# A change to a kernel

A Trainium2 kernel in raw Bass. Each change is traced through the code before it is run; then its result is given, and at the end why.

## The inputs

From the reference program:

~~~python
kernel_name = 'mk_hybrid_d1_jaxref_r4_37da21'
~~~

The reference program's inputs, by name, type and shape:

~~~text
L0_attn_a_x: float32 [2, 2048, 256]
L0_attn_a_Wqkv: float32 [256, 192]
L0_attn_a_Wout: float32 [64, 256]
L0_attn_a_bout: float32 [256]
L0_attn_b_Wq: float32 [256, 256]
L0_attn_b_bq: float32 [256]
L0_attn_b_Wk: float32 [256, 256]
L0_attn_b_bk: float32 [256]
L0_attn_b_Wv: float32 [256, 256]
L0_attn_b_bv: float32 [256]
L0_attn_b_Wo: float32 [256, 256]
L0_attn_b_bo: float32 [256]
L0_ffn_ln_gamma: float32 [256]
L0_ffn_ln_beta: float32 [256]
L0_ffn_abel_w: float32 [256, 256]
L0_ffn_abel_b: float32 [256]
L0_ffn_moe_gate_w: float32 [256, 8]
L0_ffn_moe_gate_b: float32 [8]
L0_ffn_ew1: float32 [8, 256, 512]
L0_ffn_eb1: float32 [8, 512]
L0_ffn_ew2: float32 [8, 512, 256]
L0_ffn_eb2: float32 [8, 256]
L0_ffn_gens: float32 [3, 256, 256]
L0_ffn_gc_w: float32 [512, 1]
L0_ffn_gc_b: float32 [1]
~~~

## The kernel

This version passes the check below. Parts that the changes do not touch are left out, as marked.

~~~python
from contextlib import ExitStack
import concourse.bass as bass
from concourse import mybir
F32, BF16, I32 = mybir.dt.float32, mybir.dt.bfloat16, mybir.dt.int32
ACT, ALU, AX = mybir.ActivationFunctionType, mybir.AluOpType, mybir.AxisListType
P = 128
EPS = 1e-5
BANK = 512
LOWEST = -3.0e38
def build(nc, d, out):
    B, N, C = d["L0_attn_a_x"].shape
    HD = d["L0_attn_a_Wout"].shape[0]
    E, _, H = d["L0_ffn_ew1"].shape
    NROT = d["L0_ffn_gens"].shape[0]
    HEADS = 8
    DH = HD // HEADS
    T = B * N
    NT = T // P
    BT = N // P
    KC = C // P
    HC = H // P
    GT = BANK // P
    NG = NT // GT
    SLOTS = 2 * T // P + E - 1
    REGION = T + P
    CW = C + 2
    WORK = 7176
    ROUTE = 672
    QROW = 32
    ctx = ExitStack()
    with ctx:
        def sb(name, shape, dt=F32):
            return ctx.enter_context(nc.sbuf_tensor(name, shape, dt))
        taken = []
        def sem(name):
            taken.append(nc.alloc_semaphore(name))
            return taken[-1]
        def release(first):
            nc.clear_and_free_semaphores(taken[first:])
            del taken[first:]
            nc.all_engine_barrier()
# ... lines 42 to 68 left out
        zero = sb("zero", [P, CW])
# ... lines 70 to 74 left out
        bank = ctx.enter_context(nc.psum_tensor("bank", [P, 8, BANK], F32))
        xg = nc.dram_tensor("slots_in", (E * REGION + P, CW), F32).ap()
        yg = nc.dram_tensor("results", (2 * T + 2 * P, CW), F32).ap()
        x_in = sem("x_in")
        class Arena:
            def __init__(self, flat):
                self.flat, self.at = flat, 0
# ... lines 82 to 96 left out
        def flat(t):
            return t[:].rearrange("p a b -> p (a b)")
        wqkv = flat(ab)[:, NT * C - KC * 3 * HD:].rearrange("p (c n) -> p c n", c=KC)
        R = flat(xh)[:, 0:KC * C].rearrange("p (c j) -> p c j", c=KC)
        def cols(view, bc):
            return view.unsqueeze(len(view.shape)).to_broadcast(list(view.shape) + [bc])
        def psum(b, n=1):
            return bank[:, b:b + n, :].rearrange("p a b -> p (a b)")
        def copy(eng, o, i, scale=1.0):
            return eng.activation(o, i, ACT.Copy, scale=scale)
        def weights():
# ... lines 108 to 110 left out
            A = a.take(NROT, KC, C)
            AT = a.take(NROT, KC, C)
            X = a.take(NROT, KC, C)
# ... lines 114 to 140 left out
            w_small, w_ew, w_gens, w_proj = sem("w_small"), sem("w_ew"), sem("w_gens"), sem("w_proj")
            zero_ok, zeroed = sem("zero_ok"), sem("blank_tile")
            consts, iotas, order = sem("consts"), sem("iotas"), sem("pool_order")
            bsel_ok, beta_mm, row_ok = sem("bsel_ok"), sem("beta_mm"), sem("row_ok")
            dve = sem("dve_order")
            g_mx, g_all, A_ok, AT_ps, AT_ok = sem("g_mx"), sem("g_all"), sem("A_ok"), sem("AT_ps"), sem("AT_ok")
# ... lines 147 to 151 left out
            HORNER = 10
            with nc.Block() as block:
                @block.sync
                def _(sp):
# ... lines 156 to 158 left out
                    small = [
                        (gam, colv("L0_ffn_ln_gamma")), (bet, colv("L0_ffn_ln_beta")),
                        (bqc, colv("L0_attn_b_bq")), (bvc, colv("L0_attn_b_bv")),
                        (abw[:, :, 0:C], chunked("L0_ffn_abel_w")), (abw[:, :, C:], chunked("L0_ffn_moe_gate_w")),
# ... lines 163 to 167 left out
                    for o, i in small:
                        sp.dma_start(o, i, allow_slow_non_contiguous=True).then_inc(w_small, 16)
                    for h in range(2):
                        sp.dma_start(gcw[:, h, :], d["L0_ffn_gc_w"][(1 - h) * C:(2 - h) * C, :].rearrange("n o -> (o n)")
                                     .partition_broadcast(P)).then_inc(w_small, 16)
                    sp.dma_start(gcb[:], d["L0_ffn_gc_b"].partition_broadcast(P)).then_inc(w_small, 16)
                    sp.wait_ge(w_gens, 16)
                    for c in range(KC):
                        sp.dma_start(ew1[:, c, :, :], d["L0_ffn_ew1"][:, c * P:(c + 1) * P, :].rearrange("e p h -> p e h")
                                     ).then_inc(w_ew, 16)
                    for c in range(HC):
                        sp.dma_start(ew2[:, c, :, :], d["L0_ffn_ew2"][:, c * P:(c + 1) * P, :].rearrange("e p h -> p e h")
                                     ).then_inc(w_ew, 16)
                    sp.wait_ge(zero_ok, 2)
                    sp.dma_start(xg[E * REGION:E * REGION + P, :], zero[:]).then_inc(zeroed, 16)
                    sp.wait_ge(zeroed, 16)
                @block.gpsimd
                def _(pool):
                    n = 0
                    def then(ins):
                        nonlocal n
                        n += 1
                        ins.then_inc(order, 1)
                        pool.wait_ge(order, n)
                    def select(t, pattern, base, cm, op, fill):
                        return pool.affine_select(out=t, in_=t, compare_op=op, fill=fill, base=base, pattern=pattern,
                                                  channel_multiplier=cm)
                    then(pool.memset(ident[:], 0.0))
                    select(ident[:], [[-1, P]], 0, 1, ALU.not_equal, 1.0).then_inc(consts, 1)
                    then(pool.memset(eye, 0.0))
                    select(eye, [[P, KC], [-1, C]], 0, 1, ALU.not_equal, 1.0).then_inc(consts, 1)
                    then(pool.memset(identb[:], 0.0))
                    select(identb[:], [[-1, P]], 0, 1, ALU.not_equal, 1.0).then_inc(consts, 1)
                    then(pool.memset(zero[:], 0.0))
                    pool.memset(zero[:, C + 1:], -1.0).then_inc(zero_ok, 1)
                    then(pool.memset(tri[:], 1.0))
                    select(tri[:], [[1, P]], 0, -1, ALU.is_gt, 0.0).then_inc(consts, 1)
# ... lines 205 to 209 left out
                    hm = hmask[:].rearrange("p (h e) -> p h e", h=HEADS)
                    then(pool.memset(hmask[:], 1.0))
                    then(select(hm, [[-DH, HEADS], [0, DH]], 0, 1, ALU.is_ge, 0.0))
                    then(select(hm, [[DH, HEADS], [0, DH]], DH - 1, -1, ALU.is_ge, 0.0))
                    pool.memset(onesb[:], 1.0).then_inc(consts, 1)
                    pool.memset(onesf[:], 1.0).then_inc(consts, 1)
                    pool.memset(mhalf[:], -0.5).then_inc(consts, 1)
                    for t in (eb1p, eb2p, abbp, vbp):
                        pool.memset(t[:], 0.0).then_inc(consts, 1)
                    pool.iota(ki, pattern=[[1, 24]], base=127, channel_multiplier=0).then_inc(iotas, 1)
                    pool.iota(ei, pattern=[[1, E]], base=-E, channel_multiplier=0).then_inc(iotas, 1)
                    pool.iota(bi, pattern=[[REGION, E]], base=0, channel_multiplier=0).then_inc(iotas, 1)
                    pool.iota(ti, pattern=[[P, NT]], base=0, channel_multiplier=0).then_inc(iotas, 1)
                    pool.iota(ri, pattern=[[2 * P, NT]], base=0, channel_multiplier=2).then_inc(iotas, 1)
                    pool.iota(zi, pattern=[[0, 1]], base=2 * T, channel_multiplier=2).then_inc(iotas, 1)
                    pool.iota(ji, pattern=[[1, SLOTS]], base=0, channel_multiplier=0).then_inc(iotas, 1)
                    pool.wait_ge(g_mx, 1)
                    pool.partition_all_reduce(gall, gmx, P, bass.bass_isa.ReduceOp.max).then_inc(g_all, 1)
                @block.vector
                def _(v):
                    n = 0
                    def then(ins):
                        nonlocal n
                        n += 1
                        ins.then_inc(dve, 1)
                        v.wait_ge(dve, n)
                    def parts(o, src, width, rows):
                        r, q = rem[0:rows, 0:width], p2[0:rows, 0:width]
                        then(v.tensor_copy(o[0:rows, :], src))
                        then(v.tensor_tensor(r, src, o[0:rows, :], ALU.subtract))
                        then(v.tensor_copy(q, r))
                        then(v.tensor_copy(o[QROW:QROW + rows, :], q))
                        then(v.tensor_tensor(r, r, q, ALU.subtract))
                        then(v.tensor_copy(o[2 * QROW:2 * QROW + rows, :], r))
                    then(v.memset(bsel, 0.0))
                    v.wait_ge(w_small, 16 * 14)
                    for c in range(KC):
                        last = v.tensor_copy(bsel[:, c, 0:E * E:E + 1], bet[:, c:c + 1].to_broadcast([P, E]))
                    last.then_inc(bsel_ok, 1)
                    v.wait_ge(iotas, 7)
                    then(v.tensor_scalar(thr.bitcast(I32), ki, 23, None, ALU.logical_shift_left))
                    v.tensor_copy(eidx[:], ei)
                    v.tensor_copy(ebase[:], bi)
                    v.tensor_copy(steps[:], ti)
                    v.tensor_copy(token[:], ri)
                    v.wait_ge(zero_ok, 1)
                    v.tensor_copy(zero[:, C:C + 1], zi).then_inc(zero_ok, 1)
                    then(v.tensor_copy(sidx[:], ji))
                    v.wait_ge(w_gens, 16)
                    then(v.tensor_reduce(gsum, gens.rearrange("p m c j -> p (m c) j"), AX.X, ALU.add,
                                         apply_absolute_value=True))
                    v.tensor_reduce(gmx, gsum, AX.X, ALU.max).then_inc(g_mx, 1)
                    v.wait_ge(g_all, 1)
                    then(v.tensor_scalar(cmp, thr, gall, None, ALU.is_lt))
                    then(v.tensor_reduce(sf, cmp, AX.X, ALU.add))
                    then(v.tensor_scalar(sf, sf, 1.0, None, ALU.max))
                    v.tensor_copy(sqi, sf).then_inc(s_ok, 1)
                    then(v.tensor_scalar(scf, sf, -1.0, 127.0, ALU.mult, ALU.add))
                    then(v.tensor_copy(scale.bitcast(I32), scf))
                    then(v.tensor_scalar(scale.bitcast(I32), scale.bitcast(I32), 23, None, ALU.logical_shift_left))
                    for m in range(NROT):
                        v.tensor_scalar(A[:, m], gens[:, m], scale, None, ALU.mult).then_inc(A_ok, 1)
                    v.wait_ge(A_ok, NROT)
                    v.wait_ge(consts, 2)
                    for m in range(NROT):
                        v.scalar_tensor_tensor(X[:, m], A[:, m], 1.0 / HORNER, eye, ALU.mult, ALU.add).then_inc(X_ok, 1)
                    for s, k in enumerate(range(HORNER - 1, 0, -1)):
                        for m in range(NROT):
                            v.wait_ge(horner_ps, NROT * s + m + 1)
                            v.scalar_tensor_tensor(X[:, m], bank[:, m, :].rearrange("p (c j) -> p c j", c=KC), 1.0 / k, eye,
                                                   ALU.mult, ALU.add).then_inc(X_ok, 1)
                    v.wait_ge(s_ok, 1)
                    s = v.value_load(sqi[0:1, 0:1], min_val=1, max_val=24)
                    with v.Fori(0, s) as i:
                        for m in range(NROT):
                            v.wait_ge(sq_Y, i * NROT + (m + 1))
# ... lines 286 to 307 left out
                def _(act):
# ... lines 309 to 311 left out
                    for q in range(4):
                        ts = slice(q * NT // 4, (q + 1) * NT // 4)
                        act.dma_start(xs[:, ts, :], d["L0_attn_a_x"].rearrange("b (n p) c -> p (b n) c", p=P)[:, ts, :]
                                      ).then_inc(x_in, 16)
# ... lines 316 to 340 left out
                def _(pe):
                    def transposed(b, src, m):
                        for kc in range(KC):
                            for ic in range(KC):
                                last = pe.transpose(bank[:, b, kc * C + ic * P:kc * C + (ic + 1) * P],
                                                    src[:, ic, kc * P:(kc + 1) * P], ident[:])
                        return last
                    def product(b, leftT, right):
                        for rc in range(KC):
                            for kc in range(KC):
                                last = pe.matmul(bank[:, b, rc * C:(rc + 1) * C], leftT[:, kc, rc * P:(rc + 1) * P],
                                                 right[:, kc, :], start=(kc == 0), stop=(kc == KC - 1))
                        return last
# ... lines 354 to 380 left out
                    product(7, AT[:, 0], X[:, 2]).then_inc(rot_Y, 1)
                    pe.wait_ge(w_small, 16 * 14)
                    pe.wait_ge(w_ew, 16 * (KC + HC))
                    pe.wait_ge(bsel_ok, 1)
                    for e in range(E):
                        for c in range(KC):
# ... lines 387 to 413 left out
        def after(eng, semaphore, value):
            if not isinstance(value, int) or value >= 1:
                eng.wait_ge(semaphore, value)
        class Norm:
            def __init__(self, name, arena):
                self.st = [arena.take(GT, 6) for _ in range(2)]
                self.sum = [arena.take(GT) for _ in range(2)]
                self.dif, self.m2, self.var = arena.take(GT), arena.take(GT), arena.take(GT)
                self.arg = [arena.take(2, GT) for _ in range(2)]
                self.root = [arena.take(2, GT) for _ in range(2)]
                self.stats_ok, self.sums_ok = sem(name + "_stats"), sem(name + "_sums")
                self.var_ok, self.arg_ok, self.root_ok = sem(name + "_var"), sem(name + "_arg"), sem(name + "_root")
            def statistics(self, v, n, tiles):
                u = n % 2
                st, dif, m2, var = self.st[u], self.dif, self.m2, self.var
                for t in range(GT):
                    v.bn_stats(st[:, t, :], tiles[:, t, :]).then_inc(self.stats_ok, 1)
                v.wait_ge(self.stats_ok, GT * (n + 1))
                v.tensor_tensor(self.sum[u], st[:, :, 1], st[:, :, 4], ALU.add).then_inc(self.sums_ok, 1)
                v.tensor_tensor(dif, st[:, :, 1], st[:, :, 4], ALU.subtract).then_inc(self.sums_ok, 1)
                v.tensor_tensor(m2, st[:, :, 2], st[:, :, 5], ALU.add).then_inc(self.sums_ok, 1)
                v.wait_ge(self.sums_ok, 3 * (n + 1))
                v.scalar_tensor_tensor(dif, dif, 0.25, dif, ALU.mult, ALU.mult).then_inc(self.var_ok, 1)
                v.wait_ge(self.var_ok, 2 * n + 1)
                v.scalar_tensor_tensor(var, m2, 1.0 / C, dif, ALU.mult, ALU.add).then_inc(self.var_ok, 1)
                v.wait_ge(self.var_ok, 2 * n + 2)
                v.tensor_scalar(self.arg[u][:, 0, :], var, EPS, None, ALU.add).then_inc(self.arg_ok, 1)
                v.tensor_scalar(self.arg[u][:, 1, :], var, 1.0 + EPS, EPS * EPS, ALU.mult, ALU.add).then_inc(self.arg_ok, 1)
            def roots(self, pool, n):
                u = n % 2
                pool.wait_ge(self.arg_ok, 2 * (n + 1))
                pool.tensor_tensor(self.root[u].rearrange("p a t -> p (a t)"), self.arg[u].rearrange("p a t -> p (a t)"),
                                   mhalf[:], ALU.pow).then_inc(self.root_ok, 1)
# ... lines 447 to 455 left out
        def context():
# ... lines 457 to 469 left out
            GB = NG // B
            fa = Arena(flat(xh)[:, KC * C:])
            HH = HC // 2
# ... lines 473 to 475 left out
            FY = (3, 7)
            assert 2 * E == 2 * NG
            with nc.Block() as block:
                @block.gpsimd
                def _(pool):
                    pool.memset(work[HD:HD + 1, 0:T], 1.0).then_inc(ones_ok, 1)
                    pool.wait_ge(ones_ok, 1)
                    for g in range(NG):
                        nrm.roots(pool, g)
                @block.vector
                def _(v):
                    v.wait_ge(x_in, 16 * 8)
                    for g in range(NG + 1):
# ... lines 489 to 499 left out
                        if g >= 1:
# ... lines 501 to 504 left out
                            v.wait_ge(kvq_ps, h + 1)
                            v.tensor_reduce(kmax.rearrange("p (t h) -> p t h", t=GT), kps, AX.X, ALU.max).then_inc(kmax_ok, 1)
                            v.wait_ge(kmax_ok, h + 1)
                            after(v, ctx_ps, h - 1)
                            v.tensor_tensor(k4, kps, cols(kmax.rearrange("p (t h) -> p t h", t=GT), DH), ALU.subtract
                                            ).then_inc(ksh_ok, 1)
                            v.wait_ge(kexp_ok, h + 1)
                            v.tensor_reduce(ksum, ks[u], AX.X, ALU.add).then_inc(ksum_ok, 1)
                            v.wait_ge(ksum_ok, 2 * h + 1)
                            v.reciprocal(ksum, ksum).then_inc(ksum_ok, 1)
# ... lines 515 to 521 left out
                    def turn(n):
                        act.wait_ge(fold_T, n + 1)
                        after(act, fold_Y, n - 1)
                        copy(act, ew2T[n % 2].rearrange("p c h -> p (c h)"), bank[:, 2, :]).then_inc(fold_TS, 1)
                    def folded(n):
                        e, hs = half(n)
                        act.wait_ge(fold_Y, n + 1)
                        copy(act, ew2[:, hs, e, :], bank[:, FY[n % 2], :].rearrange("p (h c) -> p h c", h=HH)).then_inc(fold_ok, 1)
# ... lines 530 to 554 left out
                    def turn(n):
                        e, hs = half(n)
                        after(pe, fold_TS, n)
                        for c in range(KC):
                            for h in range(HH):
                                last = pe.transpose(bank[:, 2, (c * HH + h) * P:(c * HH + h + 1) * P],
                                                    ew2[:, hs.start + h, e, c * P:(c + 1) * P], ident[:])
                        last.then_inc(fold_T, 1)
                    def fold(n):
                        pe.wait_ge(fold_TS, n + 1)
                        after(pe, fold_ok, n - 1)
                        for h in range(HH):
                            for c in range(KC):
                                last = pe.matmul(bank[:, FY[n % 2], h * C:(h + 1) * C], ew2T[n % 2][:, c, h * P:(h + 1) * P],
                                                 R[:, c, :], start=(c == 0), stop=(c == KC - 1))
                        last.then_inc(fold_Y, 1)
# ... lines 571 to 612 left out
        def mixture(r):
# ... lines 614 to 635 left out
            RING = 4
# ... lines 637 to 660 left out
            FIRST = 2 * RING - 1
            TURNS = (SLOTS - 1 - FIRST) // RING
            TAIL = FIRST + TURNS * RING
            ranks = bank[:, 4, C + E:C + E + GT * E].rearrange("p (t e) -> p t e", t=GT)
            tiles = lambda g: slice(g * GT, (g + 1) * GT)
            def over_tiles(eng, step, each=None):
                for j in range(FIRST):
                    step(j, j % RING, j // RING)
                with eng.Fori(0, TURNS) as i:
                    for k in range(RING):
                        step(i * RING + (FIRST + k), (FIRST + k) % RING, i + (FIRST + k) // RING)
                    if each:
                        each(i)
                for j in range(TAIL, SLOTS):
                    step(j, j % RING, j // RING)
            def is_last(j):
                return isinstance(j, int) and j == SLOTS - 1
            with nc.Block() as block:
                @block.vector
                def _(v):
                    n = 0
                    def then(ins):
                        nonlocal n
                        n += 1
                        ins.then_inc(dve, 1)
                        v.wait_ge(dve, n)
                    def statistics(g):
                        if r == 0:
                            v.wait_ge(att_ps, g + 1)
                            for h in range(2):
                                x2 = xs[:, g * GT + 2 * h:g * GT + 2 * h + 2, :].rearrange("p t c -> p (t c)")
                                v.tensor_tensor(x2, x2, bank[:, h, :], ALU.add).then_inc(x1_ok, 1)
                            v.wait_ge(x1_ok, 2 * (g + 1))
                        nrm.statistics(v, g, xs[:, tiles(g), :])
                    def normalise(g):
                        u = g % 2
                        v.wait_ge(nrm.root_ok, g + 1)
                        after(v, res_ok, GT * (g - 1))
                        for k in range(2):
                            v.scalar_tensor_tensor(nb[u][:, k, :], nrm.sum[u], -0.5, nrm.root[u][:, k, :], ALU.mult, ALU.mult
                                                   ).then_inc(nb_ok, 1)
                        v.tensor_scalar(c1[u], nrm.root[u][:, 0, :], 1.0, None, ALU.add).then_inc(nb_ok, 1)
                        v.wait_ge(nb_ok, 3 * (g + 1))
                        for t in range(GT):
                            v.tensor_scalar(xh[:, g * GT + t, 0:C], xs[:, g * GT + t, :], nrm.root[u][:, 1, t:t + 1],
                                            nb[u][:, 1, t:t + 1], ALU.mult, ALU.add).then_inc(xh_ok, 1)
                    eb = eidx[:].unsqueeze(1).to_broadcast([P, GT, E])
                    def best(src, m, i, onehot):
                        then(v.tensor_reduce(m, src, AX.X, ALU.max))
                        then(v.tensor_tensor(eq, src, cols(m, E), ALU.is_ge))
                        then(v.tensor_tensor(cand, eq, eb, ALU.mult))
                        then(v.tensor_reduce(i, cand, AX.X, ALU.min))
                        then(v.tensor_tensor(onehot, eb, cols(i, E), ALU.is_equal))
                    def choose(g):
                        logits = lg[g % 2]
                        oh1, oh2 = oh[:, 0, tiles(g), :], oh[:, 1, tiles(g), :]
                        v.wait_ge(lg_ok, g + 1)
                        best(logits, m1, i1, oh1)
                        v.tensor_copy(xh[:, tiles(g), C], token[:, tiles(g)]).then_inc(rows_ok, 1)
                        v.tensor_scalar(xh[:, tiles(g), C + 1], i1, float(E), None, ALU.add).then_inc(rows_ok, 1)
                        then(v.scalar_tensor_tensor(logits, oh1, LOWEST, logits, ALU.mult, ALU.add))
                        best(logits, m2, i2, oh2)
                        v.tensor_tensor(cnt[g % 2], oh1, oh2, ALU.add).then_inc(cnt_ok, 1)
                        v.tensor_tensor(dtop[:, tiles(g)], m2, m1, ALU.subtract).then_inc(d_ok, 1)
                        v.wait_ge(cnt_ok, g + 1)
                        then(v.tensor_reduce(csum, cnt[g % 2].rearrange("p t e -> p e t"), AX.X, ALU.add))
                        v.tensor_tensor(run[(g + 1) % 2], run[g % 2], csum, ALU.add).then_inc(run_ok, 1)
                        v.wait_ge(run_ok, g + 1)
                    def locate(g):
                        v.wait_ge(rank_ps, g + 1)
                        v.tensor_tensor(pos, ranks,
                                        ebase[:].unsqueeze(1).to_broadcast([P, GT, E]), ALU.add).then_inc(pos_ok, 1)
                        v.wait_ge(pos_ok, g + 1)
                        then(v.tensor_tensor(mine, oh[:, :, tiles(g), :], pos.unsqueeze(1).to_broadcast([P, 2, GT, E]), ALU.mult))
                        then(v.tensor_reduce(posf, mine, AX.X, ALU.add))
                        v.tensor_copy(slot[:, :, tiles(g)], posf).then_inc(slot_ok, 1)
                    then(v.memset(run[0], 0.0))
                    statistics(0)
                    for g in range(NG + 2):
                        if g >= 2:
                            choose(g - 2)
                        if g + 1 < NG:
                            statistics(g + 1)
                        if g < NG:
                            normalise(g)
                        if g >= 2:
                            locate(g - 2)
                    then(v.memset(ones, 1.0))
                    v.wait_ge(tot_ps, 1)
                    then(v.tensor_copy(total, bank[:, 6, 0:E]))
                    then(v.tensor_tensor(ends, total, ebase[:], ALU.add))
                    v.tensor_copy(tails, ends).then_inc(tails_ok, 1)
                    then(v.tensor_tensor(cmpn, cols(total, NT), steps[:].unsqueeze(1).to_broadcast([P, E, NT]), ALU.is_gt))
                    then(v.tensor_reduce(ntile, cmpn, AX.X, ALU.add))
                    then(v.tensor_tensor_scan(tincl, ones[:, 0:E], ntile, 0.0, ALU.mult, ALU.add))
                    sx = cols(sidx[:], E - 1)
                    then(v.tensor_tensor(cmpt, sx, tincl[:, 0:E - 1].unsqueeze(1).to_broadcast([P, SLOTS, E - 1]), ALU.is_ge))
                    then(v.tensor_reduce(texpf, cmpt, AX.X, ALU.add))
                    v.tensor_copy(texp, texpf).then_inc(texp_ok, 1)
                    then(v.tensor_tensor(weight, cmpt, ntile[:, 0:E - 1].unsqueeze(1).to_broadcast([P, SLOTS, E - 1]), ALU.mult))
                    then(v.tensor_reduce(row, weight, AX.X, ALU.add))
                    then(v.tensor_tensor(row, sidx[:], row, ALU.subtract))
                    then(v.tensor_scalar(tf, texpf, float(REGION), float(-E * REGION), ALU.mult, ALU.add))
                    then(v.scalar_tensor_tensor(row, row, float(P), tf, ALU.mult, ALU.add))
                    then(v.tensor_scalar(used, sidx[:], tincl[:, E - 1:E], None, ALU.is_lt))
                    then(v.tensor_tensor(row, row, used, ALU.mult))
                    then(v.tensor_scalar(row, row, float(E * REGION), None, ALU.add))
                    v.tensor_copy(trow, row).then_inc(texp_ok, 1)
                    v.wait_ge(ed_ok, 1)
# ... lines 770 to 772 left out
                    def copy_x(j, k, turn):
                        v.wait_ge(xrT_ps, j + 1)
                        after(v, up_ps, j - 1)
                        v.tensor_copy(xrT[k % 2].rearrange("p c n -> p (c n)"), bank[:, k % 2, 0:C]).then_inc(xrT_ok, 1)
                        b = k % RING
                        after(v, y_st, 16 * (j - RING + 1))
                        e = texpf[:, j:j + 1] if isinstance(j, int) else texpf[:, bass.ds(j, 1)]
                        v.scalar_tensor_tensor(back[b], xr[b][:, C + 1:], e, xr[b][:, C:C + 1], ALU.not_equal, ALU.add
                                               ).then_inc(back_ok, 1)
                    def gate_part(j, k):
                        v.wait_ge(y_ok, j + 1)
                        after(v, zy_ok, j)
                        y = yr[k % RING]
                        v.scalar_tensor_tensor(junk, y[:, 0:C], 1.0, gcw[:, 0, :], ALU.mult, ALU.mult,
                                               accum_out=y[:, C:C + 1]).then_inc(zy_ok, 1)
                    def dense_part(t):
                        after(v, zab_ok, t)
                        tile = lambda x: x[:, t:t + 1] if isinstance(t, int) else x[:, bass.ds(t, 1)]
                        v.scalar_tensor_tensor(prod, tile(ab)[:, 0, :], 1.0, gcw[:, 1, :], ALU.mult, ALU.mult,
                                               accum_out=tile(zab)).then_inc(zab_ok, 1)
                    def step(j, k, turn):
                        if not is_last(j):
                            copy_x(j + 1, k + 1, turn)
                        v.wait_ge(hidT_ps, j + 1)
                        after(v, dn_ps, j - 1)
                        v.tensor_copy(hidT[k % 2].rearrange("p c n -> p (c n)"), bank[:, 4 + k % 2, :]).then_inc(hidT_ok, 1)
                        if not isinstance(j, int) or j >= 2:
                            gate_part(j - 2, k - 2)
                        if isinstance(j, int):
                            if j < NT - 2 * TURNS:
                                dense_part(j)
                    v.wait_ge(gelu_ok, NG)
                    copy_x(0, 0, 0)
                    over_tiles(v, step, lambda i: [dense_part(i * 2 + (NT - 2 * TURNS + q)) for q in range(2)])
                    for j in range(SLOTS - 2, SLOTS):
                        gate_part(j, j)
                    v.wait_ge(zab_ok, NT)
                    def small(ins):
                        nonlocal n
                        n += 1
                        ins.then_inc(dve, 1)
                    def large(g, t, dense):
                        if g < 0:
                            return
                        i, q = g * GT + t, res[g % RING]
                        if dense:
                            v.scalar_tensor_tensor(xs[:, i, :], ab[:, i, :], shut[g % 2][:, t:t + 1], xs[:, i, :], ALU.mult, ALU.add
                                                   ).then_inc(xab_ok, 1)
                        else:
                            v.wait_ge(y2_ok, i + 1)
                            v.scalar_tensor_tensor(q[:, t, 0, 0:C], q[:, t, 0, 0:C], gw2[g % 2][:, t, 0:1], q[:, t, 1, 0:C],
                                                   ALU.mult, ALU.add).then_inc(y1_ok, 1)
                    for g in range(NG + 1):
                        u = g % 2
                        if g < NG:
# ... lines 828 to 830 left out
                            v.wait_ge(dve, n)
                            small(v.tensor_reduce(z[u], zz[u], AX.X, ALU.add))
                            large(g - 1, 1, True)
                            v.wait_ge(dve, n)
# ... lines 835 to 859 left out
                            xg_ = xs[:, tiles(g - 1), :]
                            v.tensor_tensor(xg_, xg_, res[(g - 1) % RING][:, :, 0, 0:C], ALU.add).then_inc(x2_ok, 1)
                @block.gpsimd
                def _(pool):
                    nrm.roots(pool, 0)
                    for g in range(NG + 2):
                        if g + 1 < NG:
                            nrm.roots(pool, g + 1)
                        if g >= 2:
                            pool.wait_ge(rows_ok, 2 * (g - 1))
                            pool.wait_ge(slot_ok, g - 1)
                            for t in range((g - 2) * GT, (g - 1) * GT):
                                for k in range(2):
                                    pool.indirect_dma_start(out=xg, out_offset=bass.IndirectOffsetOnAxis(ap=slot[:, k, t:t + 1], axis=0),
                                                            in_=xh[:, t, :], in_offset=None).then_inc(scat, 16)
                    for j in range(SLOTS):
                        pool.wait_ge(zy_ok, j + 1)
                        pool.wait_ge(back_ok, j + 1)
                        after(pool, y_st, 16 * j)
                        pool.indirect_dma_start(out=yg, out_offset=bass.IndirectOffsetOnAxis(ap=back[j % RING], axis=0),
                                                in_=yr[j % RING], in_offset=None).then_inc(y_st, 16)
                @block.sync
                def _(sp):
                    sp.wait_ge(tails_ok, 1)
                    for e in range(E):
                        at = sp.value_load(tails[0:1, e:e + 1], min_val=e * REGION, max_val=e * REGION + T)
                        sp.dma_start(xg[bass.ds(at, P), :], zero[:]).then_inc(padded, 16)
                    sp.wait_ge(texp_ok, 2)
                    sp.wait_ge(padded, 16 * E)
                    sp.wait_ge(scat, 16 * 2 * NT)
                    def fetch(j, k):
                        at = sp.value_load(trow[0:1, j:j + 1] if isinstance(j, int) else trow[0:1, bass.ds(j, 1)],
                                           min_val=0, max_val=E * REGION)
                        sp.dma_start(xr[k % RING], xg[bass.ds(at, P), :]).then_inc(x_ld[k % RING], 16)
                    def step(j, k, turn):
                        if not isinstance(j, int) or j + RING < SLOTS:
                            sp.wait_ge(back_ok, j + 1)
                            fetch(j + RING, k)
                    for j in range(RING):
                        fetch(j, j)
                    over_tiles(sp, step)
                    sp.wait_ge(y_st, 16 * SLOTS)
                    y = yg[0:2 * T, :].rearrange("(t p k) c -> p t (k c)", p=P, k=2)
                    for g in range(NG):
# ... lines 904 to 912 left out
                def _(act):
                    for g in range(NG + 1):
# ... lines 915 to 922 left out
                        if g >= 1:
                            act.wait_ge(ab_ps, g)
                            after(act, cnt_ok, g - 2)
                            copy(act, lg[(g - 1) % 2], bank[:, 4:4 + GT, C:C + E]).then_inc(lg_ok, 1)
                            act.activation(ab[:, tiles(g - 1), :], bank[:, 4:4 + GT, 0:C], ACT.Gelu
                                           ).then_inc(gelu_ok, 1)
                    act.wait_ge(d_ok, NG)
                    act.activation(dtop, dtop, ACT.Exp).then_inc(ed_ok, 1)
                    def copy_y(j, k, turn):
                        act.wait_ge(dn_ps, j + 1)
                        after(act, y_st, 16 * (j - RING + 1))
                        copy(act, yr[k % RING][:, 0:C], bank[:, 6 + k % 2, 0:C]).then_inc(y_ok, 1)
                    def step(j, k, turn):
                        act.wait_ge(up_ps, j + 1)
                        after(act, hidT_ps, j - 1)
                        act.activation(hid[k % 2], bank[:, 2 + k % 2, :], ACT.Gelu).then_inc(hid_ok, 1)
                        if not isinstance(j, int) or j >= 1:
                            copy_y(j - 1, (k - 1) % RING, turn if k >= 1 else turn - 1)
                    over_tiles(act, step)
                    copy_y(SLOTS - 1, (SLOTS - 1) % RING, (SLOTS - 1) // RING)
                    for g in range(NG + 1):
                        if g < NG:
# ... lines 945 to 953 left out
                def _(pe):
                    def attend(g):
                        after(pe, x1_ok, 2 * g)
                        for t in range(GT):
                            last = pe.matmul(bank[:, t // 2, (t % 2) * C:(t % 2 + 1) * C],
                                             qT[:, (g * GT + t) * P:(g * GT + t + 1) * P], ctxm[:, g * B // NG, :],
                                             start=True, stop=True)
                        last.then_inc(att_ps, 1)
                    def dense(g):
                        pe.wait_ge(xT_ok, g + 1)
                        after(pe, gelu_ok, g)
                        after(pe, pos_ok, g)
                        for t in range(GT):
                            o = bank[:, 4 + t, 0:C + E]
                            for c in range(KC):
                                pe.matmul(o, xT[g % 2][:, c, t * P:(t + 1) * P], abw[:, c, :], start=(c == 0), stop=False)
                            last = pe.matmul(o, onesb[0:2 * QROW + 1, :], abbp[:], start=False, stop=True)
                        last.then_inc(ab_ps, 1)
                    def rank(g):
                        pe.wait_ge(cnt_ok, g + 1)
                        pe.wait_ge(gelu_ok, g + 1)
                        o = ranks
                        pe.matmul(o, tri[:], cnt[g % 2], start=True, stop=False, skip_group_check=True)
                        pe.matmul(o, onesb[:], run[g % 2].unsqueeze(1).to_broadcast([P, GT, E]), start=False, stop=False,
                                  skip_group_check=True)
                        for t in range(GT - 1):
                            m = GT - 1 - t
                            last = pe.matmul(o[:, t + 1:, :], onesb[:], cnt[g % 2][:, t:t + 1, :].to_broadcast([P, m, E]),
                                             start=False, stop=(t == GT - 2), skip_group_check=True)
                        last.then_inc(rank_ps, 1)
                    if r == 0:
                        attend(0)
                        attend(1)
                    for g in range(NG + 2):
                        if g >= 2:
                            rank(g - 2)
                        if g < NG:
                            pe.wait_ge(xh_ok, GT * (g + 1))
                            after(pe, xT_ok, g)
                            for c in range(KC):
                                for t in range(GT):
                                    last = pe.transpose(bank[:, 2 + c, t * P:(t + 1) * P], xh[:, g * GT + t, c * P:(c + 1) * P],
                                                        ident[:])
                            last.then_inc(xT_ps, 1)
                        if 1 <= g <= NG:
                            dense(g - 1)
                        if r == 0 and g + 2 < NG:
                            attend(g + 2)
                    pe.wait_ge(run_ok, NG)
                    pe.wait_ge(gelu_ok, NG)
                    pe.matmul(bank[:, 6, 0:E], onesb[:], run[NG % 2], start=True, stop=True).then_inc(tot_ps, 1)
                    pe.wait_ge(texp_ok, 1)
                    def expert(j):
                        return pe.value_load(texp[0:1, j:j + 1] if isinstance(j, int) else texp[0:1, bass.ds(j, 1)],
                                             min_val=0, max_val=E - 1)
                    def turn_x(j, k, turn):
                        pe.wait_ge(x_ld[k % RING], turn * 16 + 16)
                        after(pe, xrT_ok, j - 1)
                        for c in range(KC):
                            last = pe.transpose(bank[:, k % 2, c * P:(c + 1) * P], xr[k % RING][:, c * P:(c + 1) * P], ident[:])
                        last.then_inc(xrT_ps, 1)
                    def up(j, k):
                        e = expert(j)
                        pe.wait_ge(xrT_ok, j + 1)
                        after(pe, hid_ok, j - 1)
                        o = bank[:, 2 + k % 2, :]
                        for c in range(KC):
                            pe.matmul(o, xrT[k % 2][:, c, :], ew1[:, c, bass.ds(e, 1), :], start=(c == 0), stop=False)
                        pe.matmul(o, sel[:, bass.ds(e, 1), :], eb1p[:], start=False, stop=True).then_inc(up_ps, 1)
                    def turn_h(j, k):
                        pe.wait_ge(hid_ok, j + 1)
                        after(pe, hidT_ok, j - 1)
                        for c in range(HC):
                            last = pe.transpose(bank[:, 4 + k % 2, c * P:(c + 1) * P], hid[k % 2][:, c * P:(c + 1) * P], ident[:])
                        last.then_inc(hidT_ps, 1)
                    def down(j, k):
                        e = expert(j)
                        pe.wait_ge(hidT_ok, j + 1)
                        after(pe, y_ok, j - 1)
                        o = bank[:, 6 + k % 2, 0:C]
                        for c in range(HC):
                            pe.matmul(o, hidT[k % 2][:, c, :], ew2[:, c, bass.ds(e, 1), :], start=(c == 0), stop=False)
                        pe.matmul(o, sel[:, bass.ds(e, 1), :], eb2p[:], start=False, stop=True).then_inc(dn_ps, 1)
                    def step(j, k, turn):
                        up(j, k)
                        if not is_last(j):
                            turn_x(j + 1, k + 1, turn + (k + 1) // RING)
                        if not isinstance(j, int) or j >= 1:
                            down(j - 1, k - 1)
                        turn_h(j, k)
                    turn_x(0, 0, 0)
                    over_tiles(pe, step)
                    down(SLOTS - 1, SLOTS - 1)
        def attention():
            a = Arena(flat(xh))
# ... lines 1049 to 1062 left out
            GB = NG // B
            chunks = [(b, i, c) for b in range(B) for i in range(BT) for c in range(i // GT + 1)]
            at = {x: n for n, x in enumerate(chunks)}
            def weighed(n):
                return at[(n - 1) // BT, (n - 1) % BT, (n - 1) % BT // GT] + 1 if n >= 1 else 0
            def blocks(i, c):
                return min(GT, i + 1 - c * GT)
            with nc.Block() as block:
                @block.gpsimd
                def _(pool):
                    for g in range(NG):
                        nrm.roots(pool, g)
                @block.vector
                def _(v):
                    for b in range(B):
# ... lines 1078 to 1087 left out
                        for i in range(BT + 1):
                            n = b * BT + i
                            if i < BT:
                                v.wait_ge(sc_ps, n + 1)
                                v.tensor_reduce(nmax[:, i:i + 1], psum(0, 4)[:, 0:(i + 1) * P], AX.X, ALU.max, negate=True).then_inc(max_ok, 1)
                            if i >= 1:
                                v.wait_ge(exp_ok, n)
# ... lines 1095 to 1207 left out
_INS = ["L0_attn_a_x", "L0_attn_a_Wqkv", "L0_attn_a_Wout", "L0_attn_a_bout", "L0_attn_b_Wq", "L0_attn_b_bq",
# ... lines 1209 to 1212 left out
def kernel(**inputs):
# ... lines 1214 to 1219 left out
    for name in _INS:
        a = _np.ascontiguousarray(inputs[name])
        arrays[f"in_{name}_dram"] = a
        aps[name] = nc.dram_tensor(f"in_{name}_dram", a.shape, _mybir.dt.from_np(a.dtype), kind="ExternalInput").ap()
    shape = arrays["in_L0_attn_a_x_dram"].shape
    out = nc.dram_tensor("out_0_dram", shape, _mybir.dt.float32, kind="ExternalOutput").ap()
# ... lines 1226 to 1229 left out
~~~

## The check

Each version is built for the chip and then run in the instruction-level simulator with its race detector on. The run must end, and the outputs must be finite and agree with the reference within bounds. A version can fail by a data race, a semaphore race, a deadlock, NaN or inf, wrong values, a read of memory that it has not written, or a refusal by the build. The simulator fills memory that was never written with NaN and refuses most reads of bytes that still belong to an earlier tile. The race detector takes semaphore waits and drains, with what follows from them, as order. Queue order serves between TensorE's matmuls and transposes, except in the row-tile case below; on another engine it does not order a compute instruction's write after an earlier compute instruction's read, whatever the distance. It also counts as data races, when nothing orders them, two engines on one PSUM bank and 32-partition quadrant, reads included; two matmuls from different row tiles of one tiling mode into one bank and quadrant; and two Pool instructions in which different Q7 cores both read or both write the same 16 partitions, the cores being counted from each operand's start partition. A wait on an engine's compute instruction covers its earlier compute instructions. Most reads of SBUF or PSUM bytes last written under another tensor's name are refused, padding included.

## Change 1, to the kernel above

~~~diff
--- before.py
+++ after.py
@@ -192,6 +192,13 @@
                     def select(t, pattern, base, cm, op, fill):
                         return pool.affine_select(out=t, in_=t, compare_op=op, fill=fill, base=base, pattern=pattern,
                                                   channel_multiplier=cm)
+                    pool.iota(ki, pattern=[[1, 24]], base=127, channel_multiplier=0).then_inc(iotas, 1)
+                    pool.iota(ei, pattern=[[1, E]], base=-E, channel_multiplier=0).then_inc(iotas, 1)
+                    pool.iota(bi, pattern=[[REGION, E]], base=0, channel_multiplier=0).then_inc(iotas, 1)
+                    pool.iota(ti, pattern=[[P, NT]], base=0, channel_multiplier=0).then_inc(iotas, 1)
+                    pool.iota(ri, pattern=[[2 * P, NT]], base=0, channel_multiplier=2).then_inc(iotas, 1)
+                    pool.iota(zi, pattern=[[0, 1]], base=2 * T, channel_multiplier=2).then_inc(iotas, 1)
+                    pool.iota(ji, pattern=[[1, SLOTS]], base=0, channel_multiplier=0).then_inc(iotas, 1)
                     then(pool.memset(ident[:], 0.0))
                     select(ident[:], [[-1, P]], 0, 1, ALU.not_equal, 1.0).then_inc(consts, 1)
                     then(pool.memset(eye, 0.0))
@@ -216,13 +223,6 @@
                     pool.memset(mhalf[:], -0.5).then_inc(consts, 1)
                     for t in (eb1p, eb2p, abbp, vbp):
                         pool.memset(t[:], 0.0).then_inc(consts, 1)
-                    pool.iota(ki, pattern=[[1, 24]], base=127, channel_multiplier=0).then_inc(iotas, 1)
-                    pool.iota(ei, pattern=[[1, E]], base=-E, channel_multiplier=0).then_inc(iotas, 1)
-                    pool.iota(bi, pattern=[[REGION, E]], base=0, channel_multiplier=0).then_inc(iotas, 1)
-                    pool.iota(ti, pattern=[[P, NT]], base=0, channel_multiplier=0).then_inc(iotas, 1)
-                    pool.iota(ri, pattern=[[2 * P, NT]], base=0, channel_multiplier=2).then_inc(iotas, 1)
-                    pool.iota(zi, pattern=[[0, 1]], base=2 * T, channel_multiplier=2).then_inc(iotas, 1)
-                    pool.iota(ji, pattern=[[1, SLOTS]], base=0, channel_multiplier=0).then_inc(iotas, 1)
                     pool.wait_ge(g_mx, 1)
                     pool.partition_all_reduce(gall, gmx, P, bass.bass_isa.ReduceOp.max).then_inc(g_all, 1)
                 @block.vector
@@ -241,19 +241,12 @@
                         then(v.tensor_copy(o[QROW:QROW + rows, :], q))
                         then(v.tensor_tensor(r, r, q, ALU.subtract))
                         then(v.tensor_copy(o[2 * QROW:2 * QROW + rows, :], r))
-                    then(v.memset(bsel, 0.0))
-                    v.wait_ge(w_small, 16 * 14)
-                    for c in range(KC):
-                        last = v.tensor_copy(bsel[:, c, 0:E * E:E + 1], bet[:, c:c + 1].to_broadcast([P, E]))
-                    last.then_inc(bsel_ok, 1)
                     v.wait_ge(iotas, 7)
                     then(v.tensor_scalar(thr.bitcast(I32), ki, 23, None, ALU.logical_shift_left))
                     v.tensor_copy(eidx[:], ei)
                     v.tensor_copy(ebase[:], bi)
                     v.tensor_copy(steps[:], ti)
                     v.tensor_copy(token[:], ri)
-                    v.wait_ge(zero_ok, 1)
-                    v.tensor_copy(zero[:, C:C + 1], zi).then_inc(zero_ok, 1)
                     then(v.tensor_copy(sidx[:], ji))
                     v.wait_ge(w_gens, 16)
                     then(v.tensor_reduce(gsum, gens.rearrange("p m c j -> p (m c) j"), AX.X, ALU.add,
@@ -273,6 +266,13 @@
                     v.wait_ge(consts, 2)
                     for m in range(NROT):
                         v.scalar_tensor_tensor(X[:, m], A[:, m], 1.0 / HORNER, eye, ALU.mult, ALU.add).then_inc(X_ok, 1)
+                    then(v.memset(bsel, 0.0))
+                    v.wait_ge(w_small, 16 * 14)
+                    for c in range(KC):
+                        last = v.tensor_copy(bsel[:, c, 0:E * E:E + 1], bet[:, c:c + 1].to_broadcast([P, E]))
+                    last.then_inc(bsel_ok, 1)
+                    v.wait_ge(zero_ok, 1)
+                    v.tensor_copy(zero[:, C:C + 1], zi).then_inc(zero_ok, 1)
                     for s, k in enumerate(range(HORNER - 1, 0, -1)):
                         for m in range(NROT):
                             v.wait_ge(horner_ps, NROT * s + m + 1)
@@ -722,10 +722,6 @@
                         best(logits, m2, i2, oh2)
                         v.tensor_tensor(cnt[g % 2], oh1, oh2, ALU.add).then_inc(cnt_ok, 1)
                         v.tensor_tensor(dtop[:, tiles(g)], m2, m1, ALU.subtract).then_inc(d_ok, 1)
-                        v.wait_ge(cnt_ok, g + 1)
-                        then(v.tensor_reduce(csum, cnt[g % 2].rearrange("p t e -> p e t"), AX.X, ALU.add))
-                        v.tensor_tensor(run[(g + 1) % 2], run[g % 2], csum, ALU.add).then_inc(run_ok, 1)
-                        v.wait_ge(run_ok, g + 1)
                     def locate(g):
                         v.wait_ge(rank_ps, g + 1)
                         v.tensor_tensor(pos, ranks,
@@ -734,16 +730,18 @@
                         then(v.tensor_tensor(mine, oh[:, :, tiles(g), :], pos.unsqueeze(1).to_broadcast([P, 2, GT, E]), ALU.mult))
                         then(v.tensor_reduce(posf, mine, AX.X, ALU.add))
                         v.tensor_copy(slot[:, :, tiles(g)], posf).then_inc(slot_ok, 1)
+                        then(v.tensor_reduce(csum, cnt[g % 2].rearrange("p t e -> p e t"), AX.X, ALU.add))
+                        v.tensor_tensor(run[(g + 1) % 2], run[g % 2], csum, ALU.add).then_inc(run_ok, 1)
+                        v.wait_ge(run_ok, g + 1)
                     then(v.memset(run[0], 0.0))
                     statistics(0)
                     for g in range(NG + 2):
-                        if g >= 2:
-                            choose(g - 2)
                         if g + 1 < NG:
                             statistics(g + 1)
                         if g < NG:
                             normalise(g)
                         if g >= 2:
+                            choose(g - 2)
                             locate(g - 2)
                     then(v.memset(ones, 1.0))
                     v.wait_ge(tot_ps, 1)
@@ -866,9 +864,10 @@
                         if g + 1 < NG:
                             nrm.roots(pool, g + 1)
                         if g >= 2:
-                            pool.wait_ge(rows_ok, 2 * (g - 1))
-                            pool.wait_ge(slot_ok, g - 1)
-                            for t in range((g - 2) * GT, (g - 1) * GT):
+                            h = g - 2
+                            pool.wait_ge(rows_ok, 2 * (h + 1))
+                            pool.wait_ge(slot_ok, h + 1)
+                            for t in range(h * GT, (h + 1) * GT):
                                 for k in range(2):
                                     pool.indirect_dma_start(out=xg, out_offset=bass.IndirectOffsetOnAxis(ap=slot[:, k, t:t + 1], axis=0),
                                                             in_=xh[:, t, :], in_offset=None).then_inc(scat, 16)
@@ -971,7 +970,7 @@
                         last.then_inc(ab_ps, 1)
                     def rank(g):
                         pe.wait_ge(cnt_ok, g + 1)
-                        pe.wait_ge(gelu_ok, g + 1)
+                        pe.wait_ge(gelu_ok, min(g + 2, NG))
                         o = ranks
                         pe.matmul(o, tri[:], cnt[g % 2], start=True, stop=False, skip_group_check=True)
                         pe.matmul(o, onesb[:], run[g % 2].unsqueeze(1).to_broadcast([P, GT, E]), start=False, stop=False,
@@ -985,8 +984,6 @@
                         attend(0)
                         attend(1)
                     for g in range(NG + 2):
-                        if g >= 2:
-                            rank(g - 2)
                         if g < NG:
                             pe.wait_ge(xh_ok, GT * (g + 1))
                             after(pe, xT_ok, g)
@@ -995,6 +992,8 @@
                                     last = pe.transpose(bank[:, 2 + c, t * P:(t + 1) * P], xh[:, g * GT + t, c * P:(c + 1) * P],
                                                         ident[:])
                             last.then_inc(xT_ps, 1)
+                        if g >= 2:
+                            rank(g - 2)
                         if 1 <= g <= NG:
                             dense(g - 1)
                         if r == 0 and g + 2 < NG:
~~~

### Trace

1. Hunks in order.
   - Pool, `weights`: seven `iota` instructions (ki, ei, bi, ti, ri, zi, ji; `iotas`) go ahead of the `ident` memset.
   - Vector, `weights`: the bsel memset and copies (`w_small`, `bsel_ok`) and the `zero[:, C:C + 1]` copy (`zero_ok`) go after the first X writes.
   - Vector, `mixture`: the csum/run update goes from `choose` to the end of `locate`, without its `cnt_ok` wait. `choose(g - 2)` goes after `statistics` and `normalise`.
   - Pool, `mixture`: `h = g - 2` is a renaming.
   - TensorE: `rank` waits for `gelu_ok` at `min(g + 2, NG)` instead of `g + 1`, and `rank(g - 2)` goes after the transposes, still ahead of `dense(g - 1)`.

2. Do the early iotas disturb anyone? Vector still waits `v.wait_ge(iotas, 7)`, which only all seven can meet. `then` on Pool uses its own semaphore `order`, whose count is not altered. The backing storage of ki to ji is partly left out, so aliasing cannot be judged. The printed order closes on `iotas, 7`.

3. Can the moved bsel and zero work starve something? sync waits `zero_ok, 2`: Pool gives 1 with no wait on Vector beforehand, and Vector gives the second after X. Before that, Vector needs `w_gens`, `g_all`, `A_ok`, `consts`. Pool reaches `pool.wait_ge(g_mx, 1)` after its memsets and then gives `g_all`. sync issues the `small` loads before waiting on `zero_ok`, so `w_small` = 16·14 does not need it. TensorE asks `bsel_ok` only after the last rotation product, and Vector passes the bsel copies before its own Horner waits. No cycle appears. The Vector `then` count stays in program order, so each `dve` value is still matched.

4. The removed `v.wait_ge(cnt_ok, g + 1)`: who orders the cnt write before the csum reduce? `locate(g)` begins with `v.wait_ge(rank_ps, g + 1)`, and `rank(g)` waits `cnt_ok, g + 1` before its matmuls. The chain covers it. run[0] for group 0 is memset under `then`. rank(1) reads run[1], written in locate(0): its `cnt_ok, 2` increment comes from choose(1), which Vector issues after `v.wait_ge(run_ok, 1)`. That data order also holds.

5. The Pool renaming: h = 0 gives `rows_ok` 2, `slot_ok` 1, tiles 0 to GT-1; before, g = 2 gave 2·1, 1 and the same tiles. Identical for the last trip as well.

6. What does `gelu_ok` count? The Gelu into `ab[:, tiles(g - 1), :]` adds 1 per scalar trip g >= 1, after `act.wait_ge(ab_ps, g)`. So `gelu_ok` = k needs `ab_ps` = k, and `ab_ps` rises by 1 at the end of each `dense`. The later `pe.wait_ge(gelu_ok, NG)` agrees with one per group.

7. Run TensorE by hand, with NG at least 2 (`attend(0)` and `attend(1)` both index groups, and NG equals E by the assert).
   - g = 0: transposes of group 0; no rank, no dense.
   - g = 1: transposes of group 1, then dense(0): `ab_ps` = 1. ScalarE trip 1 raises `gelu_ok` to 1.
   - g = 2: transposes of group 2 if 2 < NG, then rank(0): `cnt_ok, 1`, then `pe.wait_ge(gelu_ok, min(2, NG))`, that is 2.

   Is the second Gelu able to run? ScalarE trip 2 asks `act.wait_ge(ab_ps, 2)`. The second `ab_ps` increment is the end of dense(1), and dense(1) is called at g = 2 below `rank(g - 2)` in TensorE's own stream. TensorE is stopped at the wait in rank(0), so dense(1) is never issued.

8. Could another increment supply the missing one? The printed `gelu_ok` increment is the only one, and `dense(g)` with `after(pe, gelu_ok, g)` expects exactly g Gelus before the group-g writes to banks 4 to 7. At that moment `gelu_ok` is 1. The cycle is rank(0) on `gelu_ok` 2, the Gelu of group 1 on `ab_ps` 2, dense(1) behind rank(0). A middle trip has the same shape: rank(g-2) asks g, while only g-1 denses have been issued. The last trip g = NG+1 would ask NG with NG denses issued, but it is never reached.

9. Does anything fail ahead of it? Vector at g = 2 runs choose(0), gives `cnt_ok`, then stops in locate(0) at `rank_ps, 1`. Pool stops at `slot_ok, 1`. The bank question for `ranks` in bank 4 beside dense's output never arises, as rank(0) writes nothing. The choose/normalise exchange keeps `lg_ok`: logits of group 0 are copied at ScalarE trip 1, and trip 2 has no positive `cnt_ok` demand. No race shows before the stop.

10. Weighing: the `weights` moves close on printed waits, and the run update closes through `rank_ps`. The `gelu_ok` threshold meets a cycle on every schedule, in the first `mixture`, before any expert work. The forecast is a deadlock at rank(0).

Verdict before the run: it deadlocks (chance of passing: 2 in 100).

### Result

The version deadlocked.

~~~text
DeadlockException: Deadlock detected!
simulate(): machine quiescent with 23 timeline(s) still parked — deadlock:
  core 0 I-1727: parked on SemWait { wait: SyncWait { sync_type: semaphore, id: 118, ant_name: Some("m0_rank_ps"), wait_mode: sem_ge_imm, wait_value: Some(1), wait_reg: None }, receive_overhead_ns: 7 }
  core 0 I-2699: parked on SemWait { wait: SyncWait { sync_type: semaphore, id: 120, ant_name: Some("m0_slot"), wait_mode: sem_ge_imm, wait_value: Some(1), wait_reg: None }, receive_overhead_ns: 8 }
  core 0 I-3341: parked on SemWait { wait: SyncWait { sync_type: semaphore, id: 127, ant_name: Some("m0_tails"), wait_mode: sem_ge_imm, wait_value: Some(1), wait_reg: None }, receive_overhead_ns: 0 }
  core 0 I-3758: parked on SemWait { wait: SyncWait { sync_type: semaphore, id: 113, ant_name: Some("m0_dense_ps"), wait_mode: sem_ge_imm, wait_value: Some(2), wait_reg: None }, receive_overhead_ns: 8 }
[cut]
~~~

## Trying a fix

Step 7 found it: `m0_dense_ps` at 2 is likely ScalarE's `ab_ps` wait, `m0_rank_ps` at 1 Vector's in `locate(0)`, `m0_slot` at 1 Pool's, `m0_tails` sync's. TensorE's line is cut. `rank(g)` needs only its own group's Gelu, count `g + 1`.

~~~diff
--- before.py
+++ after.py
@@ -971,5 +971,5 @@
                     def rank(g):
                         pe.wait_ge(cnt_ok, g + 1)
-                        pe.wait_ge(gelu_ok, min(g + 2, NG))
+                        pe.wait_ge(gelu_ok, g + 1)
                         o = ranks
                         pe.matmul(o, tri[:], cnt[g % 2], start=True, stop=False, skip_group_check=True)
~~~

At trip g, `rank(g - 2)` now asks for g - 1 Gelus, and g - 1 denses precede it. Bank 4 stays ordered: that Gelu has ended, and `dense(g - 1)` still waits for `pos_ok`. The moved run update closes through `rank_ps` and the next `cnt_ok`. The remaining risk is storage shared in left-out lines, around the moved iotas, bsel and `zi`, which the deadlock might have hidden. Chance of passing: 88 in 100.

The patched version passed the check.

The pass confirms the threshold of `g + 1` and shows no second fault behind the deadlock; the patched version was not run on a chip. The patch cures the fault. It gives up only the raised count: `rank` still stands after the transposes, and the other moves remain. The risk from storage in left-out lines did not show, but no run tested a hunk alone. No other printed place needs mending.

## Why change 1 failed

The rule comes from the code: a wait cannot be met by work queued behind it. Before the change, rank(0) asked `gelu_ok` for 1, which dense(0), issued a trip earlier, makes reachable. That count also holds the write to `ranks` until the Gelu of group 0 has read bank 4.

dense(1) also needs `pos_ok` 1, which locate(0) gives only after rank(0). Moving `rank` below `dense` would therefore be no cure.

A chip would hang too (not run). The Trainium skill's "Debugging Trainium Hangs" lists unsatisfiable semaphore waits as a cause.

The trace in hindsight. The trace's forecast was right and reached the real cause. Steps 6 to 8 decided it.

Step 8 missed the second tie, `after(pe, pos_ok, g)` in `dense`, which closes the cycle even apart from TensorE's queue order.

Step 2 left the storage of ki to ji open because its lines are left out. The patched version keeps the early iotas, the moved bsel and zero work and the moved run update, so the check accepts them together. Step 4's `cnt_ok` chain for `run` is sound in the code: choose(g) follows the `run_ok` wait of locate(g - 1). The patched version has no `run_ok` wait in `rank`, so it passes on that chain.

To carry over. When a wait's threshold is raised, or its place among an engine's instructions moves, count the increments reachable from work already issued ahead of it. Follow each producer back to see whether its own trigger stands behind the wait on the same queue, or needs, through other engines, a signal that the wait holds back.
